# A change to a kernel

A Trainium2 kernel in Tile. Each change is traced through the code before it is run; then its result is given, and at the end why.

## The inputs

From the reference program:

~~~python
kernel_name = 'mk_adaln_d1_jaxref_r4_0a29e5'
_drawn_inputs = setup_inputs
def setup_inputs(seed: int=0):
    np.random.seed(seed)
    _w = jnp.asarray
    def _L0_attn_setup():
        import jax, jax.numpy as jnp
        import numpy as np
        B, C, L = (64, 128, 1024)
        key = jax.random.key(seed)
        x = jax.random.normal(key, (B, C, L), dtype=jnp.float32)
        return {'x': x}
    _L0_attn_in = _L0_attn_setup()
    def _L0_ffn_setup():
        import jax, jax.numpy as jnp
        import numpy as np
        D_MODEL = 1024
        D_FF = 2752
        key = jax.random.key(seed)
        k1, k2, k3, k4 = jax.random.split(key, 4)
        x = jax.random.normal(k1, (2, 512, D_MODEL), dtype=jnp.float32)
        W_gate = jax.random.normal(k2, (D_FF, D_MODEL), dtype=jnp.float32) * D_MODEL ** (-0.5)
        W_up = jax.random.normal(k3, (D_FF, D_MODEL), dtype=jnp.float32) * D_MODEL ** (-0.5)
        W_down = jax.random.normal(k4, (D_MODEL, D_FF), dtype=jnp.float32) * D_FF ** (-0.5)
        return {'x': x, 'W_gate': W_gate, 'W_up': W_up, 'W_down': W_down}
    _L0_ffn_in = _L0_ffn_setup()
    _L0_c = _w((lambda *s: np.random.randn(*s).astype(np.float32) * 0.05)(2, 1024))
    _L0_wmod = _w((lambda *s: np.random.randn(*s).astype(np.float32) * 0.05)(1024, 6 * 1024) * 1024 ** (-0.5))
    _d = {'L0_attn_x': _L0_attn_in['x'], 'L0_ffn_W_gate': _L0_ffn_in['W_gate'], 'L0_ffn_W_up': _L0_ffn_in['W_up'], 'L0_ffn_W_down': _L0_ffn_in['W_down'], 'L0_c': _L0_c, 'L0_wmod': _L0_wmod}
    _x0 = _d['L0_attn_x']
    _d['L0_attn_x'] = jax.random.normal(jax.random.fold_in(jax.random.key(seed), 1), (2, 2048, 1024), dtype=_x0.dtype)
    del _x0
    return _d
def setup_inputs(seed=0):
    import zlib
    import numpy as np
    out = dict(_drawn_inputs(seed))
    spreads = {}
    factors = {}
    for name, (base, spread) in spreads.items():
        noise = np.random.default_rng([zlib.crc32(name.encode()), seed]).standard_normal(out[name].shape)
        drawn = base * np.exp(spread * noise) if base else spread * noise
        out[name] = jnp.asarray(drawn.astype(out[name].dtype))
    for name, factor in factors.items():
        out[name] = (out[name] * factor).astype(out[name].dtype)
    return out
~~~

## The kernel

This version passes the check below. Parts that the changes do not touch are left out, as marked.

~~~python
from contextlib import ExitStack
import concourse.bass as bass
import concourse.tile as tile
from concourse import bass_isa, mybir
from concourse._compat import with_exitstack
from concourse.masks import make_identity
F32 = mybir.dt.float32
F16 = mybir.dt.float16
I32 = mybir.dt.int32
AF = mybir.ActivationFunctionType
ALU = mybir.AluOpType
AX = mybir.AxisListType
PSUM = bass.MemoryType.PSUM
DRAM = bass.MemoryType.DRAM
P = 128
D = 1024
KB = D // P
NTOK = 2048
NCH = NTOK // P
FF = 2752
NF = FF // P
FT = FF - NF * P
NP = NF // 2
KD = 20
KH = KD // 2
TU = 256
NU = NTOK // TU
EPS = 1e-5
KSC = 4096.0
BF16 = mybir.dt.bfloat16
GU_STEPS = (("X", 1), ("Y", 6), ("Z", 5), ("X", 2), ("Y", 7), ("Z", 3), ("Y", 4))
DN_STEPS = (("X", 1), ("Z", 5), ("Y", 6), ("X", 2), ("Y", 7), ("Z", 3), ("Y", 4))
PARTS = ((0, 0), (0, 1), (1, 0))
@with_exitstack
def adaln_kernel(ctx, tc, x, xT, wgp, wg20, wgl, wd, wd20, wd21, wmod, cT, out, nunits=NU):
    nc = tc.nc
    V, S, G, T, Q = nc.vector, nc.scalar, nc.gpsimd, nc.tensor, nc.sync
    const = ctx.enter_context(tc.tile_pool(name="const", bufs=1))
    small = ctx.enter_context(tc.tile_pool(name="small", bufs=2))
    tmp = ctx.enter_context(tc.tile_pool(name="tmp", bufs=2))
    evp = ctx.enter_context(tc.tile_pool(name="evp", bufs=2))
    wp = ctx.enter_context(tc.tile_pool(name="wp", bufs=5))
    dr = ctx.enter_context(tc.tile_pool(name="dr", bufs=1, space=DRAM))
    ps = ctx.enter_context(tc.tile_pool(name="ps", bufs=2, space=PSUM))
    def ct(shape, name, dt=F32):
        return const.tile(shape, dt, tag=name, name=name)
    big = ct([P, 3, KB * 2 * TU], "big")
    hbt = ct([P, 8 * 4 * TU], "hbt")
    H = ct([P, NF + 1, 2, TU], "H")
    rot = ct([P, 2 * KH * TU], "rot")
    hp = ct([P, 2, 2, 2 * TU], "hp", F16)
    wt = ct([P, 2, 2, KB, P], "wt", F16)
    bct = ct([P, 2, 2, TU], "bct")
    hb = hbt.bitcast(F16).rearrange("p (o h k c) -> p o h k c", o=8, h=2, k=4)
    rot16 = rot.bitcast(F16).rearrange("p (s h k c) -> p s h k c", s=2, h=2, k=KH)
    zt = big[:, 2].rearrange("p (k n c) -> p k n c", k=KB, n=2)
    flat = lambda t: t.rearrange("p a b -> p (a b)")
    def xtile(u):
        return big[:, u % 2].rearrange("p (k n c) -> p k n c", k=KB, n=2)
    ident = ct([P, P], "ident")
    make_identity(nc, ident)
    ones = ct([P, P], "ones")
# ... lines 63 to 65 left out
    def pow2_tail(pe, s, inv):
        r = small.tile([P, 1], F32, tag="p2r", name="p2r")
        V.reciprocal(r, pe)
        V.tensor_single_scalar(s, r, KSC, ALU.mult)
        V.tensor_single_scalar(inv, pe, 1.0 / KSC, ALU.mult)
    def pow2_from_sumsq(col, s, inv):
        a = small.tile([P, 1], F32, tag="p2a", name="p2a")
        G.partition_all_reduce(a, col, P, bass_isa.ReduceOp.max)
        b = small.tile([P, 1], F32, tag="p2b", name="p2b")
        V.tensor_single_scalar(b, a, 1e-30, ALU.max)
        c = small.tile([P, 1], I32, tag="p2c", name="p2c")
        V.tensor_scalar(c, b.bitcast(I32), 1, 0x7F800000, ALU.logical_shift_right, ALU.bitwise_and)
        d = small.tile([P, 1], I32, tag="p2d", name="p2d")
        V.tensor_single_scalar(d, c, 0x20000000, ALU.add)
        pow2_tail(d.bitcast(F32), s, inv)
    def sumsq(src, col):
        n = src.shape[-1] * (src.shape[-2] if src.ndim > 2 else 1)
        j = evp.tile([P, D], BF16, tag="junk", name="junk", bufs=1)
        p = src.shape[0]
        jv = j[0:p, 0:n]
        if src.ndim > 2:
            jv = jv.rearrange("p (a b) -> p a b", a=src.shape[1])
        S.activation(jv, src, AF.Square, accum_out=col)
    def rsqrt(dst, v, shape, pool, tag):
        s = pool.tile(shape, F32, tag=tag, name=tag + "s")
        S.activation(s, v, AF.Sqrt, bias=epst)
        n = shape[-1]
        for o in range(0, n, P):
            V.reciprocal(dst[:, o:min(n, o + P)], s[:, o:min(n, o + P)])
        V.scalar_tensor_tensor(s, v, EPS, dst, ALU.add, ALU.mult)
        V.tensor_tensor(s, s, dst, ALU.mult)
        V.tensor_scalar(s, s, -0.5, 1.5, ALU.mult, ALU.add)
        V.tensor_tensor(dst, dst, s, ALU.mult)
    def split(dst_hi, dst_lo, src, s, on_pool=False):
        if on_pool:
            G.tensor_scalar(dst_hi, src, s, 0.0, ALU.mult, ALU.add)
        else:
            S.activation(dst_hi, src, AF.Copy, scale=s)
        V.scalar_tensor_tensor(dst_lo, src, s, dst_hi, ALU.mult, ALU.subtract)
    csT = ct([P, KB, 2], "csT")
    Q.dma_start(csT, cT)
    S.activation(csT, csT, AF.Silu)
    nwm = [0]
    def mod_section(j):
        pm = [ps.tile([P, 512], F32, tag="Z", name=f"pm{j}_{h}") for h in range(2)]
        for kk in range(KB // 2):
            o = 4 * (nwm[0] % 5)
            nwm[0] += 1
            wm = H[:, o:o + 4].rearrange("p (k a) n c -> p k (a n c)", k=2)
            Q.dma_start(wm, wmod[2 * kk * P:(2 * kk + 2) * P, j * D:(j + 1) * D].rearrange("(k p) e -> p k e", p=P))
            for i in range(2):
                k = 2 * kk + i
                for h in range(2):
                    T.matmul(pm[h][0:2, :], csT[:, k, :], wm[:, i, h * 512:(h + 1) * 512],
                             start=k == 0, stop=k == KB - 1)
        row = [evp.tile([P, 512], F32, tag="ev", name=f"row{j}_{h}", bufs=3) for h in range(2)]
        for h in range(2):
            S.copy(row[h][0:2], pm[h][0:2, :])
        pt = ps.tile([P, KB, 2], F32, tag="X", name=f"pt{j}")
        for k in range(KB):
            T.transpose(pt[:, k, :], row[k // 4][0:2, (k % 4) * P:(k % 4 + 1) * P], ident[0:2, 0:2])
        m = ct([P, KB, 2], f"mod{j}")
        V.tensor_copy(m, pt)
        return m
    def gate(g):
        sg = small.tile([P, KB, 2], F32, tag="sg", name="sg")
        V.tensor_scalar(sg, g, 0.0, None, ALU.is_ge)
        V.tensor_scalar(sg, sg, 2.0, -1.0, ALU.mult, ALU.add)
        ab = small.tile([P, KB, 2], F32, tag="ab", name="ab")
        V.tensor_scalar(ab.bitcast(I32), g.bitcast(I32), 0x7FFFFFFF, None, ALU.bitwise_and)
        V.tensor_single_scalar(ab, ab, 0.25, ALU.max)
        V.tensor_tensor(g, ab, sg, ALU.mult)
    NG = NCH // 4
    mom0 = ct([P, KB, NG, 6], "mom0")
    s1 = ct([P, KB, NG], "s1")
    z11 = ct([P, KB, NG], "z11")
    z01 = ct([P, KB, NG], "z01")
    xnat = [v.rearrange("p (c e) -> p c e", c=4)
            for v in (hbt[:, 0:4 * D], hbt[:, 4 * D:8 * D], big[:, 1], rot[:, 0:4 * D])]
    stat = [dr.tile([2, 2, 4 * P], F32, tag=f"stat{g}", name=f"stat{g}") for g in range(NG)]
    mods = {}
    def load_group(g):
        xg = [xnat[2 * (g % 2) + n] for n in range(2)]
        for c in range(0, 4, 2):
            for n in range(2):
                t0 = (4 * g + c) * P
                Q.dma_start(xg[n][:, c:c + 2], x[n, t0:t0 + 2 * P, :].rearrange("(c p) e -> p c e", p=P))
        xgs[g] = xg
    xgs = {}
    def stats(g):
        xg = xgs[g]
        tok = small.tile([P, 2, 2, 4], F32, tag="tok", name="tok")
        for c0 in range(0, 4, 2):
            cc = slice(c0, c0 + 2)
            vv = small.tile([P, 2, 2], F32, tag="vv", name="vv")
            mv = small.tile([P, 2, 2], F32, tag="mv", name="mv")
            sm = small.tile([P, 2], F32, tag="sm", name="sm")
            for c in range(2):
                junk = evp.tile([P, D], BF16, tag="junk", name="junk", bufs=1)
                S.activation(junk, xg[1][:, c0 + c, :], AF.Copy, accum_out=sm[:, c:c + 1])
                st = small.tile([P, 2, 6], F32, tag="bst", name="bst")
                for h in range(2):
                    V.bn_stats(out=st[:, h, :], in_=xg[0][:, c0 + c, h * 512:(h + 1) * 512])
                V.bn_aggr(out=mv[:, c, :], in_=st)
            V.tensor_single_scalar(tok[:, 1, 1, cc], sm, -1.0 / D, ALU.mult)
            for c in range(2):
                junk = evp.tile([P, D], BF16, tag="junk", name="junk", bufs=1)
                S.activation(junk, xg[1][:, c0 + c, :], AF.Square, bias=tok[:, 1, 1, c0 + c:c0 + c + 1],
                             accum_out=sm[:, c:c + 1])
            V.tensor_single_scalar(tok[:, 1, 0, cc], mv[:, :, 0], -1.0, ALU.mult)
            V.tensor_copy(vv[:, 0], mv[:, :, 1])
            V.tensor_single_scalar(vv[:, 1], sm, 1.0 / D, ALU.mult)
            rg = small.tile([P, 4], F32, tag="rg", name="rg")
            rsqrt(rg, vv.rearrange("p n c -> p (n c)"), [P, 4], small, "rq")
            V.tensor_copy(tok[:, 0, :, cc], rg.rearrange("p (n c) -> p n c", n=2))
            for c in range(c0, c0 + 2):
                for n in range(2):
                    G.tensor_scalar(xg[n][:, c, :], xg[n][:, c, :], tok[:, 1, n, c:c + 1], tok[:, 0, n, c:c + 1],
                                    ALU.add, ALU.mult)
        p16 = ps.tile([P, P], F32, tag="st", name="p16")
        T.transpose(p16[0:16, :], tok.rearrange("p w n c -> p (w n c)"), ident)
        rows = evp.tile([P, 512], F32, tag="ev", name="rows", bufs=3)[0:16, 0:P]
        V.tensor_copy(rows, p16[0:16, :])
        Q.dma_start(stat[g].rearrange("w n (c p) -> (w n c) p", p=P), rows)
    def moments(g):
        xg = xgs[g]
        for k in range(KB):
            pz = [ps.tile([P, 512], F32, tag="XY"[n], name=f"pz{n}") for n in range(2)]
            for n in range(2):
                for c in range(4):
                    T.transpose(pz[n][:, c * P:(c + 1) * P], xg[n][:, c, k * P:(k + 1) * P], ident)
            V.bn_stats(out=mom0[:, k, g, :], in_=pz[0])
            z1 = evp.tile([P, 512], F32, tag="e1", name="z1")
            S.activation(z1, pz[1], AF.Copy, accum_out=s1[:, k, g:g + 1])
            sumsq(z1, z11[:, k, g:g + 1])
            pr = evp.tile([P, 512], F32, tag="sil", name="pr")
            V.tensor_tensor_reduce(pr, pz[0], z1, 1.0, 0.0, ALU.mult, ALU.add, accum_out=z01[:, k, g:g + 1])
# ... lines 203 to 206 left out
    inv_wd = ct([P, 5], "inv_wd")
    dgu = {(p, i): dr.tile([P, 2 * min(2, NF - 2 * p) * 4 * P], F16, tag=f"dgu{p}_{i}", name=f"dgu{p}_{i}")
           for p in range(NP + 1) for i in range(1, 8)}
    dgl = dr.tile([P, 2 * KB * P], F16, tag="dgl", name="dgl")
    dwd = {(m, i): dr.tile([P, 2 * KH * P], F16, tag=f"dwd{m}_{i}", name=f"dwd{m}_{i}")
           for m in range(4) for i in range(1, 8)}
    def wtile(n, name):
        return wp.tile([P, 2 * KH * P], F16, tag="w", name=name)[:, 0:n]
    def gu_src(p):
        return wgp[p] if p < NP else wg20
    ORDER = [i for _, i in GU_STEPS]
    PLAIN = {1: 0, 2: 1, 4: 3}
    AHEAD0, AHEAD1 = 3, 4
    def scale_of(sq, s, inv):
        c = small.tile([P, 1], F32, tag="sqc", name="sqc")
        V.tensor_reduce(c, sq, AX.X, ALU.max)
        pow2_from_sumsq(c, s, inv)
    def combine(q, i):
        a11, a12, a21, a22 = q
        if i == 6:
            G.tensor_tensor(a21, a11, a21, ALU.subtract)
            G.tensor_tensor(a22, a22, a21, ALU.subtract)
        if i == 5:
            G.tensor_tensor(a11, a22, a11, ALU.add)
        if i == 3:
            G.tensor_tensor(a12, a12, a22, ALU.subtract)
        return {3: a12, 5: a11, 6: a22, 7: a21}[i]
    class Pair:
        def __init__(self, p, slots):
            self.p, self.n = p, min(2, NF - 2 * p) * 4 * P
            self.q = [t[:, 0:self.n] for t in slots]
            self.s = s_gu[:, p:p + 1]
            self.sq = small.tile([P, 4], F32, tag="sqp", name="sqp", bufs=3)
            self.w = {}
        def load(self):
            for i in (0, 2, 3, 1):
                Q.dma_start(self.q[i], gu_src(self.p)[:, i])
        def sums(self, i):
            sumsq(self.q[i], self.sq[:, i:i + 1])
        def scale(self):
            scale_of(self.sq, self.s, inv_gu[:, self.p:self.p + 1])
            V.tensor_scalar(inv_f[:, self.p:self.p + 1], inv_gu[:, self.p:self.p + 1], mods["inv_h"], None, ALU.mult)
        def block(self, i):
            w = self.w[i] = wtile(2 * self.n, "wq")
            split(w[:, 0:self.n], w[:, self.n:], self.q[i], self.s, on_pool=i % 2 == 1)
            if i != 2:
                Q.dma_start(dgu[self.p, (1, 2, 0, 4)[i]], w)
        def operand(self, i):
            w = self.w[i] = wtile(2 * self.n, "wo")
            if i in PLAIN:
                Q.dma_start(w, dgu[self.p, i])
            else:
                split(w[:, 0:self.n], w[:, self.n:], combine(self.q, i), self.s)
                Q.dma_start(dgu[self.p, i], w)
    WDX, WDW = 2, 4
    P1, S1_ = 3, 2
    def four(base):
        return [base[:, i * D:(i + 1) * D] for i in range(4)]
    def ring(p):
        hpf = hp.rearrange("p a b c -> p (a b c)").bitcast(F32)
        at = lambda j: rot[:, j % 6 * D:(j % 6 + 1) * D] if j % 6 < 5 else hpf
        return [at(4 * p + j) for j in (0, 3, 1, 2)]
    def prep_wd():
        n = KH * P
        h = n // 2
        q = [rot[:, i * n:(i + 1) * n] for i in range(4)]
        wf = wt.rearrange("p a b c d -> p (a b c d)")
        place = [wf[:, i * n:(i + 1) * n] for i in range(3)] + [hp.rearrange("p a b c -> p (a b c)")[:, 0:n]]
        nh = 0
        for m in range(4):
            for i in range(4):
                Q.dma_start(q[i], wd[m][:, i])
            for _ in range(WDW):
                yield
            sq = small.tile([P, 8], F32, tag="sqd", name="sqd")
            for i in range(4):
                for g in range(2):
                    sumsq(q[i][:, g * h:(g + 1) * h], sq[:, 2 * i + g:2 * i + g + 1])
                if i % 2:
                    yield
            scale_of(sq, s_wd, inv_wd[:, m:m + 1])
            for i in (4, 1, 2, 6, 5, 7, 3):
                src = q[PLAIN[i]] if i in PLAIN else combine(q, i)
                for g in range(2):
                    w = place[nh % 4]
                    nh += 1
                    split(w[:, 0:h], w[:, h:n], src[:, g * h:(g + 1) * h], s_wd)
                    Q.dma_start(dwd[m, i][:, g * n:(g + 1) * n], w)
                yield
        r, r1 = rot[:, 0:D], rot[:, D:2 * D]
        V.memset(r1, 0.0)
        Q.dma_start(r, wd20)
        Q.dma_start(r1[0:FT], wd21)
        sq = small.tile([P, 2], F32, tag="sqt", name="sqt")
        for i, rr in enumerate((r, r1)):
            sumsq(rr, sq[:, i:i + 1])
        scale_of(sq, s_wd, inv_wd[:, 4:5])
        for i, rr in enumerate((r, r1)):
            ww = wt[:, i].rearrange("p h m c -> p h (m c)")
            split(ww[:, 0], ww[:, 1], rr, s_wd)
        yield
    def prep_left_over():
        r = zt.rearrange("p k n c -> p (k n c)")[:, 0:D]
        Q.dma_start(r, wgl)
        w = wtile(2 * D, "wl0")
        sq = small.tile([P, 1], F32, tag="sq1", name="sq1")
        sumsq(r, sq)
        s = small.tile([P, 1], F32, tag="swl", name="swl")
        pow2_from_sumsq(sq, s, inv_gu[:, NP + 1:NP + 2])
        V.tensor_scalar(inv_f[:, NP + 1:NP + 2], inv_gu[:, NP + 1:NP + 2], mods["inv_h"], None, ALU.mult)
        split(w[:, 0:D], w[:, D:], r, s)
        Q.dma_start(dgl, w)
        return w
    def mod_b():
        sb = mod_section(3)
        cb = mod_section(4)
        gb = mod_section(5)
        gate(gb)
        b1 = ct([P, KB, 2], "b1")
        V.tensor_single_scalar(b1, cb, 1.0, ALU.add)
        mx = small.tile([P, 2], F32, tag="mx", name="mx")
        V.tensor_reduce(mx[:, 0:1], b1.rearrange("p k n -> p (k n)"), AX.X, ALU.max, apply_absolute_value=True)
        V.tensor_reduce(mx[:, 1:2], sb.rearrange("p k n -> p (k n)"), AX.X, ALU.max, apply_absolute_value=True)
        V.scalar_tensor_tensor(mx[:, 0:1], mx[:, 0:1], 33.0, mx[:, 1:2], ALU.mult, ALU.add)
        ma = small.tile([P, 1], F32, tag="ma", name="ma")
        G.partition_all_reduce(ma, mx[:, 0:1], P, bass_isa.ReduceOp.max)
        V.tensor_single_scalar(ma, ma, 1e-15, ALU.max)
        pe = small.tile([P, 1], F32, tag="mpe", name="mpe")
        V.tensor_scalar(pe.bitcast(I32), ma.bitcast(I32), 0x7F800000, None, ALU.bitwise_and)
        sh = ct([P, 1], "sh")
        inv_h = ct([P, 1], "inv_h")
        pow2_tail(pe, sh, inv_h)
        V.tensor_scalar(b1, b1, sh, None, ALU.mult)
        V.tensor_scalar(sb, sb, sh, None, ALU.mult)
        mods.update(b1=b1, sb=sb, gb=gb, inv_h=inv_h)
    alpha = ct([P, 2, 2, KB], "alpha")
    beta = ct([P, 2, KB], "beta")
    def prep(u):
        xt, z = xtile(u), zt
        Q.dma_start(xt.rearrange("p k n c -> p (k n c)"), xT[u])
        Q.dma_start(bct, stat[u // 2][:, :, u % 2 * TU:(u % 2 + 1) * TU].partition_broadcast(P))
        E = V
        nb = [bct[:, i].rearrange("p n c -> p (n c)") for i in range(2)]
        f3 = lambda t: t.rearrange("p k n c -> p k (n c)")
        zf, xf = f3(z), f3(xt)
        for q in range(0, KB, 2):
            for k in range(q, q + 2):
                V.tensor_tensor(zf[:, k], xf[:, k], nb[1], ALU.add)
                V.tensor_tensor(zf[:, k], zf[:, k], nb[0], ALU.mult)
            yield
        new_acc = lambda: tmp.tile([P, 2 * TU], F32, tag="acc", name="acc", bufs=1)
        def total(acc):
            pm = ps.tile([P, 2 * TU], F32, tag="st", name="pst")
            T.matmul(pm, ones, acc, start=True, stop=True)
            return pm
        acc = new_acc()
        for q in range(KB):
            o = tmp.tile([P, 2, TU], F32, tag="o", name="o", bufs=3)
            for n in range(2):
                S.activation(o[:, n], z[:, q, 0], AF.Identity, scale=alpha[:, n, 0, q:q + 1], bias=beta[:, n, q:q + 1])
                V.scalar_tensor_tensor(o[:, n], z[:, q, 1], alpha[:, n, 1, q:q + 1], o[:, n], ALU.mult, ALU.add)
            E.tensor_tensor(xt[:, q], xt[:, q], o, ALU.add)
            if q:
                E.tensor_tensor(acc, xf[:, 0] if q == 1 else acc, xf[:, q], ALU.add)
            yield
        pm = total(acc)
        mean = tmp.tile([P, 2 * TU], F32, tag="r2", name="mean")
        S.copy(mean, pm)
        yield
        acc = new_acc()
        for q in range(KB):
            V.tensor_tensor(zf[:, q], xf[:, q], mean, ALU.subtract)
            if q == 0:
                S.activation(acc, zf[:, q], AF.Square)
            else:
                sq = tmp.tile([P, 2 * TU], F32, tag="o", name="sq", bufs=3)
                S.activation(sq, zf[:, q], AF.Square)
                E.tensor_tensor(acc, acc, sq, ALU.add)
            if q % 2:
                yield
        pv = total(acc)
        r2 = tmp.tile([P, 2 * TU], F32, tag="r2", name="r2")
        rsqrt(r2, pv, [P, 2 * TU], tmp, "r2")
        yield
        r2 = r2.rearrange("p (n c) -> p n c", n=2)
        for n in range(2):
            for q in range(KB):
                V.scalar_tensor_tensor(z[:, q, n], z[:, q, n], mods["b1"][:, q, n:n + 1], r2[:, n],
                                       ALU.mult, ALU.mult)
                S.activation(z[:, q, n], z[:, q, n], AF.Identity, bias=mods["sb"][:, q, n:n + 1])
                if q % 2:
                    yield
    def right_gu():
        b11, b12, b21, b22 = (zt[:, 4 * i:4 * i + 4, n] for i in range(2) for n in range(2))
        def op(i, src):
            S.copy(hb[:, i, 0], src)
            V.tensor_tensor(hb[:, i, 1], src, hb[:, i, 0], ALU.subtract)
        op(1, b11)
        V.tensor_tensor(b11, b12, b11, ALU.subtract)
        yield
        op(5, b11)
        V.tensor_tensor(b11, b22, b11, ALU.subtract)
        yield
        op(6, b11)
        op(2, b21)
        yield
        V.tensor_tensor(b21, b21, b11, ALU.subtract)
        op(0, b12)
        V.tensor_tensor(b12, b22, b12, ALU.subtract)
        yield
        op(7, b12)
        op(3, b22)
        yield
        op(4, b21)
        yield
    hb0 = hbt[:, 0:KB * 2 * TU].bitcast(F16).rearrange("p (h k c) -> p h k c", h=2, k=KB)
    def right_gu_plain():
        zf = zt.rearrange("p k n c -> p k (n c)")
        for k in range(0, KB, 2):
            kk = slice(k, k + 2)
            S.copy(hb0[:, 0, kk], zf[:, kk])
            V.tensor_tensor(hb0[:, 1, kk], zf[:, kk], hb0[:, 0, kk], ALU.subtract)
    def gu_plain(p, tick, asq):
        nf = min(2, NF - 2 * p)
        inv = inv_f[:, p:p + 1]
        pt = {(m, f): ps.tile([P, 2, TU], F32, tag="XYZ"[(4 * p + 2 * m + f) % 3], name=f"g{m}{f}")
              for m in range(2) for f in range(nf)}
        for i in range(4):
            m, kh = i // 2, i % 2
            w = pairs[p].w.pop(i).rearrange("p (h f k c) -> p h f k c", h=2, f=nf, k=4)
            for f in range(nf):
                for k in range(4):
                    for j, (wa, ha) in enumerate(PARTS):
                        T.matmul(pt[m, f].rearrange("p n c -> p (n c)"), w[:, wa, f, k], hb0[:, ha, 4 * kh + k],
                                 start=kh == 0 and k == 0 and j == 0, stop=kh == 1 and k == 3 and j == 2)
            if kh:
                for f in range(nf):
                    if m == 0:
                        sil = evp.tile([P, 2, TU], F32, tag="ev", name="silp", bufs=3)
                        S.activation(sil, pt[m, f], AF.Silu, scale=inv)
                        pt["s", f] = sil
                    else:
                        V.scalar_tensor_tensor(H[:, 2 * p + f], pt[m, f], inv, pt["s", f], ALU.mult, ALU.mult)
            tick(i)
        sumsq(H[:, 2 * p:2 * p + nf].rearrange("p f n c -> p (f n c)"), asq[:, p:p + 1])
    def run_gen(g):
        return next(g, 0) != 0
    gbw = ct([P, KB, 2], "gbw")
    gbt = ct([P, KB, 2], "gbt")
    def gu_pair(u, p, ws, asq, tick):
        nf = min(2, NF - 2 * p)
        acc = {a: ps.tile([P, 2, TU], F32, tag=a, name=f"p{a}") for a in "XYZ"}
        pt = {a: acc[a][:, 0:nf] for a in "XYZ"}
        inv = inv_f[:, p:p + 1]
        et = lambda tag, **kw: evp.tile([P, 2, TU], F32, tag=tag, name=tag, **kw)[:, 0:nf]
# ... lines 462 to 487 left out
                V.tensor_tensor(u2, pt["Z"], u2, ALU.add)
# ... lines 489 to 497 left out
    def gu_left_over(u, w, asq):
        pl = ps.tile([P, 2, TU], F32, tag="X", name="pl")
# ... lines 500 to 508 left out
        sl = evp.tile([P, 2, TU], F32, tag="sil", name="sil")
        up = evp.tile([P, 2, TU], F32, tag="ev", name="up", bufs=3)
# ... lines 511 to 515 left out
    def unit(u, side, nxt):
        xt = xtile(u)
        asq = small.tile([P, NP + 2], F32, tag="asq", name="asq")
        sc = [small.tile([P, 1], F32, tag=f"sA{i}", name=f"sA{i}") for i in range(2)]
        iv = [small.tile([P, 1], F32, tag=f"iA{i}", name=f"iA{i}") for i in range(2)]
        def close_scale(i, lo, hi):
            c = small.tile([P, 1], F32, tag="cm", name="cm")
            V.tensor_reduce(c, asq[:, lo:hi], AX.X, ALU.max)
            pow2_from_sumsq(c, sc[i], iv[i])
        hq = {(i, n): H[:, KH * i:KH * (i + 1), n] for i in range(2) for n in range(2)}
        b11, b12, b21, b22 = hq[0, 0], hq[0, 1], hq[1, 0], hq[1, 1]
        CH = ((0, 4), (4, 7), (7, 10))
        def right_dn(si):
            i = DN_STEPS[si][1]
            dst = rot16[:, si % 2]
            for lo, hi in CH:
                c = lambda t: t[:, lo:hi]
                if i == 5:
                    G.tensor_tensor(c(b11), c(b12), c(b11), ALU.subtract)
                if i == 6:
                    G.tensor_tensor(c(b11), c(b22), c(b11), ALU.subtract)
                if i == 7:
                    G.tensor_tensor(c(b12), c(b22), c(b12), ALU.subtract)
                if i == 4:
                    G.tensor_tensor(c(b21), c(b21), c(b11), ALU.subtract)
                src = c({1: b11, 5: b11, 6: b11, 2: b21, 7: b12, 3: b22, 4: b21}[i])
                split(dst[:, 0, lo:hi], dst[:, 1, lo:hi], src, sc[0])
        wd_gen = prep_wd()
        over = []
        for p in range(NP + 1):
            if u == 0:
                def tick(i):
                    build0(4 * p + i + 1 + AHEAD0)
                    if p + 2 <= NP and i == 3 - AHEAD0:
                        pairs[p + 2] = Pair(p + 2, four(big[:, 1 + p % 2]))
                        pairs[p + 2].load()
                    if p + 2 <= NP:
                        if 0 < i < 3:
                            pairs[p + 2].sums(2 * i - 2)
                            pairs[p + 2].sums(2 * i - 1)
                        if i == 3:
                            pairs[p + 2].scale()
                    if p:
                        run_gen(wd_gen)
                        if i % WDX == 0:
                            run_gen(wd_gen)
                    if p == NP:
                        if i == 0:
                            over.append(prep_left_over())
                        run_gen(side)
                gu_plain(p, tick, asq)
            elif u == 1:
                def tick(si):
                    build1(7 * p + si + 1 + AHEAD1)
                    if si == 0 and p + 1 <= NP:
                        pairs[p + 1] = Pair(p + 1, ring(p + 1))
                        pairs[p + 1].load()
                    if p >= P1 and si % S1_ == 0:
                        run_gen(side)
                gu_pair(u, p, pairs[p].w.pop, asq, tick)
            else:
                def ws(i):
                    n = 2 * min(2, NF - 2 * p) * 4 * P
                    w = wtile(n, f"w{p}_{i}")
                    Q.dma_start(w, dgu[p, i])
                    return w
                def tick(si):
                    if si % 3 == 0:
                        run_gen(side)
# ... lines 585 to 587 left out
        if u == 0:
            for _ in wd_gen:
                pass
            w = over[0]
        else:
            w = wtile(2 * D, "wl")
            Q.dma_start(w, dgl)
        right_dn(0)
        gu_left_over(u, w, asq)
        close_scale(1, NP, NP + 2)
        if u == 0:
            for m in range(KB):
                V.tensor_scalar(gbw[:, m], mods["gb"][:, m], inv_wd[:, m % 4:m % 4 + 1], None, ALU.mult)
            V.tensor_scalar(gbt, mods["gb"], inv_wd[:, 4:5], None, ALU.mult)
        cA = small.tile([P, KB, 2], F32, tag="cA", name="cA")
        cB = small.tile([P, KB, 2], F32, tag="cB", name="cB")
        V.tensor_scalar(cA, gbw, iv[0], None, ALU.mult)
        V.tensor_scalar(cB, gbt, iv[1], None, ALU.mult)
        acc = {(a, h): ps.tile([P, 2, TU], F32, tag=a, name=f"d{a}{h}") for a in "XYZ" for h in range(2)}
        def add_to(a, h, j, m, n):
            V.scalar_tensor_tensor(xt[:, m, n], acc[a, h][:, j], cA[:, m, n:n + 1], xt[:, m, n], ALU.mult, ALU.add)
        TO = {0: ("12", "21", "22"), 1: ("22",), 2: ("12",), 3: ("11",), 4: ("22",), 5: ("12",), 6: ("21",)}
        seen = set()
        for si, (a, i) in enumerate(DN_STEPS):
            if si + 1 < 7:
                right_dn(si + 1)
            else:
                for f in range(2):
                    n = FT if f else P
                    split(hp[0:n, f, 0], hp[0:n, f, 1], H[0:n, KD + f].rearrange("p n c -> p (n c)"), sc[1][0:n])
            for mm in range(4):
                h, j = mm // 2, mm % 2
                w = wtile(2 * KH * P, f"wd{i}_{mm}")
                Q.dma_start(w, dwd[mm, i])
                w = w.rearrange("p (g h k c) -> p g h k c", g=2, h=2, k=KH // 2)
                for k in range(KH):
                    for jj, (wa, ha) in enumerate(PARTS):
                        T.matmul(acc[a, h][:, j], w[:, k // 5, wa, k % 5], rot16[:, si % 2, ha, k], start=(a, h) not in seen,
                                 stop=k == KH - 1 and jj == 2, skip_group_check=True)
                        seen.add((a, h))
            for h in range(2):
                for to in TO[si]:
                    for j in range(2):
                        add_to(a, h, j, 2 * h + j + 4 * (to[0] == "2"), int(to[1] == "2"))
            if nxt is not None:
                if si < 4:
                    for _ in range(4):
                        run_gen(side)
                if si == 3:
                    for _ in side:
                        pass
                if si >= 4:
                    run_gen(nxt)
                    run_gen(nxt)
        if u == 0 and nxt is not None:
            pairs[0] = Pair(0, ring(0))
            pairs[0].load()
            for i in range(AHEAD1 + 1):
                build1(i)
        for m in range(KB):
            pB = ps.tile([P, 2 * TU], F32, tag="XZ"[m % 2], name="pB")
            for i in range(6):
                k, (wa, ha) = i // 3, PARTS[i % 3]
                n = FT if k else P
                T.matmul(pB, wt[0:n, k, wa, m, :], hp[0:n, k, ha, :], start=i == 0, stop=i == 5)
            for n in range(2):
                V.scalar_tensor_tensor(xt[:, m, n], pB[:, n * TU:(n + 1) * TU], cB[:, m, n:n + 1], xt[:, m, n],
                                       ALU.mult, ALU.add)
            if m % 2:
                Q.dma_start(out[u][:, m - 1:m + 1], xt[:, m - 1:m + 1].rearrange("p m n c -> p m (n c)"))
    def build0(g):
        if g // 4 <= NP:
            pairs[g // 4].block(g % 4)
    def build1(g):
        if g // 7 <= NP:
            pairs[g // 7].operand(ORDER[g % 7])
    pairs = {0: Pair(0, four(big[:, 1]))}
    mods[0] = mod_section(0)
    load_group(0)
    load_group(1)
    stats(0)
    g0 = prep(0)
    stats(1)
    moments(0)
    load_group(2)
    mods[1] = mod_section(1)
    stats(2)
    moments(1)
    load_group(3)
    stats(3)
    moments(2)
    for _ in range(4):
        next(g0)
    moments(3)
    mods[2] = mod_section(2)
    pairs[0].load()
    for i in range(4):
        pairs[0].sums(i)
    sa, ca, ga = mods[0], mods[1], mods[2]
    nk = lambda t: t.rearrange("p k n -> p n k")
    bn = lambda t: nk(t).unsqueeze(2).broadcast_to([P, 2, 2, KB])
# ... lines 689 to 691 left out
    V.tensor_single_scalar(a1, ca, 1.0, ALU.add)
    gate(ga)
    aa = nmk("aa")
    V.tensor_tensor(aa, bn(a1), bm(a1), ALU.mult)
# ... lines 696 to 704 left out
    for k in range(KB):
        V.bn_aggr(out=mv0[:, k, :], in_=mom0[:, k])
    V.tensor_single_scalar(Sz[:, :, 0], mv0[:, :, 0], float(NTOK), ALU.mult)
    V.tensor_tensor(Zz[:, 0, 0], mv0[:, :, 0], mv0[:, :, 0], ALU.mult)
# ... lines 709 to 723 left out
    V.tensor_tensor(mx, Zz[:, :, 0], Zz[:, :, 1], ALU.max)
    V.tensor_tensor(Zz, Zz, over_m(mx), ALU.subtract)
    S.activation(Zz, Zz, AF.Exp, scale=float(NTOK) ** -0.5)
    V.tensor_tensor(mx, Zz[:, :, 0], Zz[:, :, 1], ALU.add)
    V.reciprocal(mx, mx)
    V.tensor_tensor(Zz, Zz, over_m(mx), ALU.mult)
    V.tensor_tensor(Zz, Zz, eye, ALU.add)
    V.tensor_tensor(Zz, Zz, bn(ga), ALU.mult)
    V.tensor_tensor(alpha, Zz, bm(a1), ALU.mult)
    V.tensor_tensor(us, Zz, bm(sa), ALU.mult)
    V.tensor_tensor(beta, us[:, :, 0], us[:, :, 1], ALU.add)
    pairs[1] = Pair(1, four(rot))
    pairs[1].load()
    mod_b()
    pairs[0].scale()
    for i in range(AHEAD0 + 1):
        build0(i)
    for _ in g0:
        pass
    right_gu_plain()
    for i in range(4):
        pairs[1].sums(i)
    pairs[1].scale()
    for u in range(nunits):
        last = u + 1 == nunits
        unit(u, iter(()) if last else prep(u + 1), None if last else right_gu())
def layouts(L0_attn_x, L0_ffn_W_gate, L0_ffn_W_up, L0_ffn_W_down, L0_c, L0_wmod):
    import numpy as np
    A = np.ascontiguousarray
    x = A(L0_attn_x)
    n = NF * P
    gate = np.asarray(L0_ffn_W_gate)
    up = np.asarray(L0_ffn_W_up)
    down = np.asarray(L0_ffn_W_down)
    wm = np.stack([w[:n].reshape(NF, P, 2, 4, P).transpose(0, 4, 2, 3, 1) for w in (gate, up)], axis=2)
    wgp = A(wm[:2 * NP].reshape(NP, 2, P, 4, 4 * P).transpose(0, 2, 3, 1, 4).reshape(NP, P, 4, 8 * P))
    wg20 = A(wm[2 * NP].reshape(P, 4, 4 * P))
    wgl = A(np.concatenate([w[n:].reshape(FT, KB, P).transpose(2, 1, 0) for w in (gate, up)], axis=2).reshape(P, D))
    dT = down.T
    d6 = dT[:KD * P].reshape(2, KH, P, 2, 4, P).transpose(4, 2, 3, 0, 1, 5)
    return dict(
        x=x,
        xT=A(x.reshape(2, NU, TU, KB, P).transpose(1, 4, 3, 0, 2).reshape(NU, P, KB * 2 * TU)),
        wgp=wgp,
        wg20=wg20,
# ... lines 769 to 773 left out
        cT=A(np.asarray(L0_c).reshape(2, KB, P).transpose(2, 1, 0)),
    )
def kernel(**inputs):
# ... lines 777 to 781 left out
    for name, a in layouts(**{k: np.asarray(v) for k, v in inputs.items()}).items():
        arrays[f"in_{name}_dram"] = a
        args[name] = nc.dram_tensor(f"in_{name}_dram", a.shape, mybir.dt.from_np(a.dtype), kind="ExternalInput").ap()
    args["out"] = nc.dram_tensor("out_0_dram", (NU, P, KB, 2 * TU), F32, kind="ExternalOutput").ap()
# ... lines 786 to 792 left out
~~~

## The check

Each version is built for the chip and then run in the instruction-level simulator with its race detector on. The run must end, and the outputs must be finite and agree with the reference within bounds. A version can fail by a data race, a semaphore race, a deadlock, NaN or inf, wrong values, a read of memory that it has not written, or a refusal by the build. The simulator fills memory that was never written with NaN and refuses most reads of bytes that still belong to an earlier tile. Tile gives a tile its slot at its first write; tiles of one tag take their slots in the order in which the code first writes them, while other ready work may be reordered; a deadlock over slots is found when the kernel is built.

## Change 1, to the kernel above

~~~diff
--- before.py
+++ after.py
@@ -30,6 +30,7 @@
 BF16 = mybir.dt.bfloat16
 GU_STEPS = (("X", 1), ("Y", 6), ("Z", 5), ("X", 2), ("Y", 7), ("Z", 3), ("Y", 4))
 DN_STEPS = (("X", 1), ("Z", 5), ("Y", 6), ("X", 2), ("Y", 7), ("Z", 3), ("Y", 4))
+LAST = ((0, 0, 0, P), (0, 0, 1, P), (0, 1, 0, P), (1, 0, 0, P), (1, 1, 0, FT))
 PARTS = ((0, 0), (0, 1), (1, 0))
 @with_exitstack
 def adaln_kernel(ctx, tc, x, xT, wgp, wg20, wgl, wd, wd20, wd21, wmod, cT, out, nunits=NU):
@@ -102,31 +103,40 @@
         else:
             S.activation(dst_hi, src, AF.Copy, scale=s)
         V.scalar_tensor_tensor(dst_lo, src, s, dst_hi, ALU.mult, ALU.subtract)
-    csT = ct([P, KB, 2], "csT")
-    Q.dma_start(csT, cT)
-    S.activation(csT, csT, AF.Silu)
+    csT = ct([P, KB, 32], "csT")
+    V.memset(csT, 0.0)
+    craw = small.tile([P, KB, 2], F32, tag="craw", name="craw", bufs=1)
+    Q.dma_start(craw, cT)
+    S.activation(csT[:, :, 0:2], craw, AF.Silu)
+    sel = ct([P, 2, 2], "sel")
+    iv4 = ident.rearrange("p (a h c) -> p a h c", a=2, h=2)[:, :, :, 0:2]
+    V.tensor_tensor(sel, iv4[:, 0], iv4[:, 1], ALU.add)
     nwm = [0]
-    def mod_section(j):
-        pm = [ps.tile([P, 512], F32, tag="Z", name=f"pm{j}_{h}") for h in range(2)]
+    slots = [H[:, 4 * i:4 * i + 4].rearrange("p (k a) n c -> p k (a n c)", k=2) for i in range(5)]
+    slots.insert(3, wt.rearrange("p a b c d -> p (a b c d)").bitcast(F32).rearrange("p (k c) -> p k c", k=2))
+    def mod_section(j, slots, tag):
+        pm = ps.tile([P, 512], F32, tag=tag, name=f"pm{j}")
         for kk in range(KB // 2):
-            o = 4 * (nwm[0] % 5)
+            wm = slots[nwm[0] % len(slots)]
             nwm[0] += 1
-            wm = H[:, o:o + 4].rearrange("p (k a) n c -> p k (a n c)", k=2)
             Q.dma_start(wm, wmod[2 * kk * P:(2 * kk + 2) * P, j * D:(j + 1) * D].rearrange("(k p) e -> p k e", p=P))
             for i in range(2):
-                k = 2 * kk + i
                 for h in range(2):
-                    T.matmul(pm[h][0:2, :], csT[:, k, :], wm[:, i, h * 512:(h + 1) * 512],
-                             start=k == 0, stop=k == KB - 1)
-        row = [evp.tile([P, 512], F32, tag="ev", name=f"row{j}_{h}", bufs=3) for h in range(2)]
-        for h in range(2):
-            S.copy(row[h][0:2], pm[h][0:2, :])
-        pt = ps.tile([P, KB, 2], F32, tag="X", name=f"pt{j}")
-        for k in range(KB):
-            T.transpose(pt[:, k, :], row[k // 4][0:2, (k % 4) * P:(k % 4 + 1) * P], ident[0:2, 0:2])
-        m = ct([P, KB, 2], f"mod{j}")
-        V.tensor_copy(m, pt)
-        return m
+                    o = 32 * (2 * i + h)
+                    T.matmul(pm[o:o + 32], csT[:, 2 * kk + i], wm[:, i, h * 512:(h + 1) * 512],
+                             start=kk == 0, stop=kk == KB // 2 - 1, skip_group_check=True)
+            yield
+        row = evp.tile([P, 512], F32, tag="ev", name=f"row{j}", bufs=3)
+        S.copy(row, pm)
+        pt = ps.tile([P, KB // 2, 2, 2], F32, tag=tag, name=f"pt{j}")
+        for k in range(KB // 2):
+            T.matmul(pt[:, k], row[:, k * P:(k + 1) * P], sel, start=k == 0, stop=k == KB // 2 - 1,
+                     skip_group_check=True)
+        m = mods[j] = ct([P, KB, 2], f"mod{j}")
+        V.tensor_copy(m.rearrange("p (h k) n -> p k h n", h=2), pt)
+    def section(j):
+        for _ in mod_section(j, slots[0:4], "Z"):
+            pass
     def gate(g):
         sg = small.tile([P, KB, 2], F32, tag="sg", name="sg")
         V.tensor_scalar(sg, g, 0.0, None, ALU.is_ge)
@@ -136,7 +146,8 @@
         V.tensor_single_scalar(ab, ab, 0.25, ALU.max)
         V.tensor_tensor(g, ab, sg, ALU.mult)
     NG = NCH // 4
-    mom0 = ct([P, KB, NG, 6], "mom0")
+    hpf = hp.rearrange("p a b c -> p (a b c)").bitcast(F32)
+    mom0 = hpf[:, 0:KB * NG * 6].rearrange("p (k g s) -> p k g s", k=KB, g=NG)
     s1 = ct([P, KB, NG], "s1")
     z11 = ct([P, KB, NG], "z11")
     z01 = ct([P, KB, NG], "z01")
@@ -263,7 +274,6 @@
     def four(base):
         return [base[:, i * D:(i + 1) * D] for i in range(4)]
     def ring(p):
-        hpf = hp.rearrange("p a b c -> p (a b c)").bitcast(F32)
         at = lambda j: rot[:, j % 6 * D:(j % 6 + 1) * D] if j % 6 < 5 else hpf
         return [at(4 * p + j) for j in (0, 3, 1, 2)]
     def prep_wd():
@@ -304,6 +314,7 @@
         for i, rr in enumerate((r, r1)):
             ww = wt[:, i].rearrange("p h m c -> p h (m c)")
             split(ww[:, 0], ww[:, 1], rr, s_wd)
+        S.copy(wt[FT:P, 1, 0], wt[0:FT, 1, 0])
         yield
     def prep_left_over():
         r = zt.rearrange("p k n c -> p (k n c)")[:, 0:D]
@@ -318,10 +329,9 @@
         Q.dma_start(dgl, w)
         return w
     def mod_b():
-        sb = mod_section(3)
-        cb = mod_section(4)
-        gb = mod_section(5)
-        gate(gb)
+        section(3)
+        section(4)
+        sb, cb = mods[3], mods[4]
         b1 = ct([P, KB, 2], "b1")
         V.tensor_single_scalar(b1, cb, 1.0, ALU.add)
         mx = small.tile([P, 2], F32, tag="mx", name="mx")
@@ -338,7 +348,7 @@
         pow2_tail(pe, sh, inv_h)
         V.tensor_scalar(b1, b1, sh, None, ALU.mult)
         V.tensor_scalar(sb, sb, sh, None, ALU.mult)
-        mods.update(b1=b1, sb=sb, gb=gb, inv_h=inv_h)
+        mods.update(b1=b1, sb=sb, inv_h=inv_h)
     alpha = ct([P, 2, 2, KB], "alpha")
     beta = ct([P, 2, KB], "beta")
     def prep(u):
@@ -355,10 +365,11 @@
                 V.tensor_tensor(zf[:, k], zf[:, k], nb[0], ALU.mult)
             yield
         new_acc = lambda: tmp.tile([P, 2 * TU], F32, tag="acc", name="acc", bufs=1)
-        def total(acc):
-            pm = ps.tile([P, 2 * TU], F32, tag="st", name="pst")
-            T.matmul(pm, ones, acc, start=True, stop=True)
-            return pm
+        def total(acc, name):
+            t = tmp.tile([P, 2 * TU], F32, tag="r2", name=name)
+            G.partition_all_reduce(t, acc, P, bass_isa.ReduceOp.add)
+            S.activation(t, t, AF.Copy, scale=1.0 / D)
+            return t
         acc = new_acc()
         for q in range(KB):
             o = tmp.tile([P, 2, TU], F32, tag="o", name="o", bufs=3)
@@ -369,9 +380,8 @@
             if q:
                 E.tensor_tensor(acc, xf[:, 0] if q == 1 else acc, xf[:, q], ALU.add)
             yield
-        pm = total(acc)
-        mean = tmp.tile([P, 2 * TU], F32, tag="r2", name="mean")
-        S.copy(mean, pm)
+        yield
+        mean = total(acc, "mean")
         yield
         acc = new_acc()
         for q in range(KB):
@@ -384,7 +394,9 @@
                 E.tensor_tensor(acc, acc, sq, ALU.add)
             if q % 2:
                 yield
-        pv = total(acc)
+        yield
+        pv = total(acc, "var")
+        yield
         r2 = tmp.tile([P, 2 * TU], F32, tag="r2", name="r2")
         rsqrt(r2, pv, [P, 2 * TU], tmp, "r2")
         yield
@@ -396,6 +408,39 @@
                 S.activation(z[:, q, n], z[:, q, n], AF.Identity, bias=mods["sb"][:, q, n:n + 1])
                 if q % 2:
                     yield
+    def first_load():
+        Q.dma_start(big[:, 0], xT[0])
+        Q.dma_start(bct, stat[0][:, :, 0:TU].partition_broadcast(P))
+        for k in range(KB):
+            for i, op in ((1, ALU.add), (0, ALU.mult)):
+                G.tensor_tensor(zf0[:, k], xf0[:, k] if i else zf0[:, k], bct[:, i].rearrange("p n c -> p (n c)"), op)
+    def first_y():
+        x0 = xtile(0)
+        pm = ps.tile([P, 2 * TU], F32, tag="st", name="pmean")
+        for q in range(KB):
+            o = tmp.tile([P, 2, TU], F32, tag="o", name="o", bufs=3)
+            for n in range(2):
+                S.activation(o[:, n], zt[:, q, 0], AF.Identity, scale=alpha[:, n, 0, q:q + 1], bias=beta[:, n, q:q + 1])
+                V.scalar_tensor_tensor(o[:, n], zt[:, q, 1], alpha[:, n, 1, q:q + 1], o[:, n], ALU.mult, ALU.add)
+            (G if q % 3 == 1 else V).tensor_tensor(x0[:, q], x0[:, q], o, ALU.add)
+            T.matmul(pm, ones, xf0[:, q], start=q == 0, stop=q == KB - 1)
+        pv = ps.tile([P, 2 * TU], F32, tag="st", name="pvar")
+        for q in range(KB):
+            V.tensor_tensor(zf0[:, q], xf0[:, q], pm, ALU.subtract)
+            sq = tmp.tile([P, 2 * TU], F32, tag="o", name="sq", bufs=3)
+            S.activation(sq, zf0[:, q], AF.Square)
+            T.matmul(pv, ones, sq, start=q == 0, stop=q == KB - 1)
+        r2 = tmp.tile([P, 2 * TU], F32, tag="r2", name="r20")
+        rsqrt(r2, pv, [P, 2 * TU], tmp, "r2")
+        for q in range(KB):
+            for n in range(2):
+                V.scalar_tensor_tensor(zt[:, q, n], zt[:, q, n], mods["b1"][:, q, n:n + 1], r2[:, n * TU:(n + 1) * TU],
+                                       ALU.mult, ALU.mult)
+                S.activation(zt[:, q, n], zt[:, q, n], AF.Identity, bias=mods["sb"][:, q, n:n + 1])
+            S.copy(hb0[:, 0, q], zf0[:, q])
+            V.tensor_tensor(hb0[:, 1, q], zf0[:, q], hb0[:, 0, q], ALU.subtract)
+    zf0 = zt.rearrange("p k n c -> p k (n c)")
+    xf0 = xtile(0).rearrange("p k n c -> p k (n c)")
     def right_gu():
         b11, b12, b21, b22 = (zt[:, 4 * i:4 * i + 4, n] for i in range(2) for n in range(2))
         def op(i, src):
@@ -420,12 +465,6 @@
         op(4, b21)
         yield
     hb0 = hbt[:, 0:KB * 2 * TU].bitcast(F16).rearrange("p (h k c) -> p h k c", h=2, k=KB)
-    def right_gu_plain():
-        zf = zt.rearrange("p k n c -> p k (n c)")
-        for k in range(0, KB, 2):
-            kk = slice(k, k + 2)
-            S.copy(hb0[:, 0, kk], zf[:, kk])
-            V.tensor_tensor(hb0[:, 1, kk], zf[:, kk], hb0[:, 0, kk], ALU.subtract)
     def gu_plain(p, tick, asq):
         nf = min(2, NF - 2 * p)
         inv = inv_f[:, p:p + 1]
@@ -541,11 +580,17 @@
                 src = c({1: b11, 5: b11, 6: b11, 2: b21, 7: b12, 3: b22, 4: b21}[i])
                 split(dst[:, 0, lo:hi], dst[:, 1, lo:hi], src, sc[0])
         wd_gen = prep_wd()
+        gb_gen = mod_section(5, slots[4:6], "st")
         over = []
         for p in range(NP + 1):
             if u == 0:
                 def tick(i):
                     build0(4 * p + i + 1 + AHEAD0)
+                    if p == 1:
+                        next(gb_gen)
+                    if p == 2 and i == 0:
+                        next(gb_gen, 0)
+                        gate(mods[5])
                     if p + 2 <= NP and i == 3 - AHEAD0:
                         pairs[p + 2] = Pair(p + 2, four(big[:, 1 + p % 2]))
                         pairs[p + 2].load()
@@ -597,8 +642,8 @@
         close_scale(1, NP, NP + 2)
         if u == 0:
             for m in range(KB):
-                V.tensor_scalar(gbw[:, m], mods["gb"][:, m], inv_wd[:, m % 4:m % 4 + 1], None, ALU.mult)
-            V.tensor_scalar(gbt, mods["gb"], inv_wd[:, 4:5], None, ALU.mult)
+                V.tensor_scalar(gbw[:, m], mods[5][:, m], inv_wd[:, m % 4:m % 4 + 1], None, ALU.mult)
+            V.tensor_scalar(gbt, mods[5], inv_wd[:, 4:5], None, ALU.mult)
         cA = small.tile([P, KB, 2], F32, tag="cA", name="cA")
         cB = small.tile([P, KB, 2], F32, tag="cB", name="cB")
         V.tensor_scalar(cA, gbw, iv[0], None, ALU.mult)
@@ -615,6 +660,7 @@
                 for f in range(2):
                     n = FT if f else P
                     split(hp[0:n, f, 0], hp[0:n, f, 1], H[0:n, KD + f].rearrange("p n c -> p (n c)"), sc[1][0:n])
+                S.copy(hp[FT:P, 1, 0], hp[0:FT, 1, 1])
             for mm in range(4):
                 h, j = mm // 2, mm % 2
                 w = wtile(2 * KH * P, f"wd{i}_{mm}")
@@ -646,10 +692,8 @@
                 build1(i)
         for m in range(KB):
             pB = ps.tile([P, 2 * TU], F32, tag="XZ"[m % 2], name="pB")
-            for i in range(6):
-                k, (wa, ha) = i // 3, PARTS[i % 3]
-                n = FT if k else P
-                T.matmul(pB, wt[0:n, k, wa, m, :], hp[0:n, k, ha, :], start=i == 0, stop=i == 5)
+            for i, (k, wa, ha, n) in enumerate(LAST):
+                T.matmul(pB, wt[0:n, k, wa, m, :], hp[0:n, k, ha, :], start=i == 0, stop=i == len(LAST) - 1)
             for n in range(2):
                 V.scalar_tensor_tensor(xt[:, m, n], pB[:, n * TU:(n + 1) * TU], cB[:, m, n:n + 1], xt[:, m, n],
                                        ALU.mult, ALU.add)
@@ -661,28 +705,24 @@
     def build1(g):
         if g // 7 <= NP:
             pairs[g // 7].operand(ORDER[g % 7])
-    pairs = {0: Pair(0, four(big[:, 1]))}
-    mods[0] = mod_section(0)
+    pairs = {0: Pair(0, four(H[:, 12:20].rearrange("p a n c -> p (a n c)")))}
     load_group(0)
     load_group(1)
     stats(0)
-    g0 = prep(0)
+    section(0)
     stats(1)
     moments(0)
     load_group(2)
-    mods[1] = mod_section(1)
+    section(1)
     stats(2)
     moments(1)
     load_group(3)
     stats(3)
     moments(2)
-    for _ in range(4):
-        next(g0)
+    first_load()
+    section(2)
     moments(3)
-    mods[2] = mod_section(2)
     pairs[0].load()
-    for i in range(4):
-        pairs[0].sums(i)
     sa, ca, ga = mods[0], mods[1], mods[2]
     nk = lambda t: t.rearrange("p k n -> p n k")
     bn = lambda t: nk(t).unsqueeze(2).broadcast_to([P, 2, 2, KB])
@@ -732,15 +772,15 @@
     V.tensor_tensor(alpha, Zz, bm(a1), ALU.mult)
     V.tensor_tensor(us, Zz, bm(sa), ALU.mult)
     V.tensor_tensor(beta, us[:, :, 0], us[:, :, 1], ALU.add)
+    for i in range(4):
+        pairs[0].sums(i)
+    mod_b()
+    pairs[0].scale()
+    first_y()
+    for i in range(AHEAD0 + 1):
+        build0(i)
     pairs[1] = Pair(1, four(rot))
     pairs[1].load()
-    mod_b()
-    pairs[0].scale()
-    for i in range(AHEAD0 + 1):
-        build0(i)
-    for _ in g0:
-        pass
-    right_gu_plain()
     for i in range(4):
         pairs[1].sums(i)
     pairs[1].scale()
~~~

### Trace

1. The diff in order.
- `LAST`: new constant of five (k, wa, ha, n) tuples.
- `csT` becomes [P, 8, 32], zeroed, with Silu written to columns 0:2 from new `craw`; new `sel` is [P, 2, 2].
- `slots`: six weight buffers, H rows 0:12, then `wt`, then H rows 12:20.
- `mod_section`: now a generator with one `pm` bank in four 32-partition strips, then `pt` by matmul; `section` drains it.
- `mom0` moves into `hp`; `hpf` moves up.
- `prep_wd`: copies `wt[0:64]` to `wt[64:128]`.
- `mod_b`: drops section 5 and its gate.
- `prep`: `total` uses `G.partition_all_reduce` into a `tmp` tile tagged "r2"; extra yields.
- `first_load` and `first_y` replace `g0` and `right_gu_plain`.
- `unit`: `gb_gen` on tag "st", `mods[5]` for `gb`, a copy into `hp[64:128, 1, 0]`, and the last matmul loop over `LAST`.
- Main order: pair 0 sits in H rows 12:20; section, sums and load calls move.

2. `mod_section` partitions. `o = 32 * (2 * i + h)` gives 0, 32, 64, 96, each output 32 partitions because `csT[:, 2*kk+i]` has 32 columns. Does `start=kk == 0` from one strip wipe another's sum? The Trainium skill's PSUM page gives the cleared region as the bank times the quadrants written, so each strip clears only its own. Row 64i+32h+n holds the partial for sample n, and the other rows are exact zeros from the memset.

3. `sel[p, h, c]` is `ident[p, 32h+c] + ident[p, 64+32h+c]`, so `pt[:, k]` sums i=0 and i=1 for each (h, n). Only k=0 has `start`; for k=1..3 the columns are disjoint with clear bits, so they overwrite. The model column is h*512 + k*128, hence block 4h+k, and `"p (h k) n -> p k h n"` with h=2 matches. Values hold.

4. Slots. Sections 0 to 4 take 20 trips over `slots[0:4]`: H 0:4, 4:8, 8:12, `wt`. `wt` is 4096 fp16, 2048 fp32, viewed as [2, 1024]; sizes agree. Section 5 starts at nwm=20, and 20 % 2 = 0 gives H 12:16, then 16:20, and so on. Pair 0's quarters live there. Are they consumed first? `build0(0..3)` issues all four blocks of pair 0 before `unit`, and the section runs in ticks of p=1. H row 12 is written by `gu_plain` only at p=6. Those accesses follow in code order on one tile, which Tile orders.

5. `gb_gen`: p=1 calls `next` for i=0..3, one per kk. At p=2, i=0, `next(gb_gen, 0)` runs the tail, sets `mods[5]`, and the default absorbs the end. `gate` then runs once, well before `gbw` reads `mods[5]`. The generators of later units are never started. `mods` is assigned before any section is called.

6. `mom0` needs 8*4*6 = 192 of the 1024 fp32 in `hpf`. `bn_aggr` reads it before `prep_wd` writes `hp` through `place`, so nothing overlaps in code order.

7. `LAST`: full-K matmul (1, 0, 0, P) uses rows 64:128 of `wt[:, 1, 0]`, now the duplicated high weights, against rows 64:128 of `hp[:, 1, 0]`, now the low activations. That gives high*high + high*low; (1, 1, 0, 64) adds low*high. The three products of `PARTS` are intact, and both copies write the rows before the loop reads them.

8. `first_load`: i=1 adds `bct[:, 1]` to x, i=0 multiplies by `bct[:, 0]`, as `prep` does. All operands are SBUF, legal for GpSimd. `first_y` has two "st" tiles, `pmean` and `pvar`, in two buffers; each Vector op takes one PSUM input. Its `r20` and the `s` inside `rsqrt` are two "r2" tiles in two slots, while `pv` is in PSUM. This call can run.

9. `prep(u)` for u ≥ 1. Which tiles of tag "r2" are live together? `tmp` is created with `bufs=2`, and no "r2" tile overrides it. `total` does `t = tmp.tile([P, 2 * TU], F32, tag="r2", name=name)`, called for "mean" and then "var". After it come `r2 = tmp.tile(..., tag="r2", name="r2")` and `rsqrt(r2, pv, [P, 2 * TU], tmp, "r2")`, in which `s = pool.tile(shape, F32, tag=tag, ...)` is "r2" again.
First writes in order:
- mean: slot 0, by the all-reduce.
- var: slot 1.
- `s`: `S.activation(s, v, AF.Sqrt, bias=epst)`. Mean's last read is the q=7 subtraction, so slot 0 frees and `s` takes it.
- `r2`: `V.reciprocal(dst[:, o:...], s[:, o:...])` at o=0 needs a slot.

10. Can a slot free for `r2`? Slot 1 holds var, whose last reader is `V.scalar_tensor_tensor(s, v, EPS, dst, ALU.add, ALU.mult)`. That reads `dst`, which is `r2`, so it must follow the reciprocals. Slot 0 holds `s`, which the reciprocals read and the same later instruction rewrites. The reciprocal therefore waits for a release that depends on its own result. Reordering cannot help, because every edge is a data edge. Before the change `pv` was a PSUM tile of tag "st", leaving only `s` and `r2` in the tag once mean was done.

11. Is the path reached? `unit(0, ...)` receives `prep(1)` as `side`, since `nunits` is 8, and drains it at si=3 with `for _ in side: pass`. The `rsqrt` call is traced for certain.

12. Remaining places. `csT` grows by 960 bytes, while `mom0` gives back 768 bytes of its own; growth is small. `ones` is set in left-out lines, but the old `total` used its product directly as the mean, consistent with 1/D and with the new `scale=1.0 / D`. The changed lines in the partly shown functions are printed.

13. Weighing: modulation, slots, tail matmul and first-unit path hold on the printed lines. The one fault is certain on every schedule: var, `s` and `r2` must coexist in two "r2" slots. It should appear when the kernel is built, before any value is computed, as a slot deadlock in `prep(1)`.

Verdict before the run: it deadlocks (chance of passing: 3 in 100).

### Result

The version deadlocked.

~~~text
DeadlockException: Deadlock detected!
Tile r2_4272 (needed by I-4275, InstReciprocal from kernel.py::95) is waiting for a slot of tag 'r2' (without tag= or offset=, a tile's tag is its name) of pool 'tmp' (bufs=2); all of that tag's slots are held by r2s_4273, var_4269.
Tile wo_4877 (needed by I-4879, InstActivation from kernel.py::104) is waiting for a slot of tag 'w' of pool 'wp' (bufs=5); all of that tag's slots are held by wo_4756, wo_4758, wo_4764, wo_4769, wo_4771.
If the tiles on a line above must be live at the same time, raise bufs= for their tag or give some of them another tag.
  line 826, in kernel: with tile.TileContext(nc) as tc:
~~~

## Trying a fix

Steps 9 and 10 found this fault: `r2_4272` at I-4275 is the reciprocal's `r2`, and `r2s_4273` and `var_4269` are `s` and var. `wo_4877` is likely downstream: its five holders await matmuls that need this prep's result. Var needs a slot outside "r2".

~~~diff
--- before.py
+++ after.py
@@ -366,6 +366,6 @@
             yield
         new_acc = lambda: tmp.tile([P, 2 * TU], F32, tag="acc", name="acc", bufs=1)
-        def total(acc, name):
-            t = tmp.tile([P, 2 * TU], F32, tag="r2", name=name)
+        def total(acc, name, tag="r2", **kw):
+            t = tmp.tile([P, 2 * TU], F32, tag=tag, name=name, **kw)
             G.partition_all_reduce(t, acc, P, bass_isa.ReduceOp.add)
             S.activation(t, t, AF.Copy, scale=1.0 / D)
@@ -396,5 +396,5 @@
                 yield
         yield
-        pv = total(acc, "var")
+        pv = total(acc, "var", tag="o", bufs=3)
         yield
         r2 = tmp.tile([P, 2 * TU], F32, tag="r2", name="r2")
~~~

Var takes one of the three "o" slots, of the same size, once an earlier `sq` has been added into `acc`. Mean, `s` and `r2` then pass through two "r2" slots, and no space is added. No further "o" tile is written until the next `prep`, after `rsqrt` has read var. The five "w" holders should drain once `right_gu` gets its input. The remaining risk is a value or race fault that the deadlock hid. Chance of passing: 85 in 100.

The patched version passed the check.

The pass confirms that the slot cycle was the fault and that the waiting "w" tile followed from it; the patched version was not run on a chip. The patch cures the fault. As far as slots go, a third "r2" slot would also let the three coexist, but only if 2048 bytes more per partition were free. The patch gives up one of three "o" slots while `rsqrt` reads var.

## Why change 1 failed

Tiles that must be live together cannot exceed the `bufs` of their tag; the rule comes from the code and the message. Before the change the variance was a PSUM tile of tag "st", so it held no slot that the helper `rsqrt` needed. The repair puts var in a tag of equal tile size, whose earlier holders are released without anything that `rsqrt` writes.

On a chip. The build stops while the instructions are being ordered, so no program exists and nothing reaches a chip.

The trace in hindsight. The forecast was right. Steps 9 and 10 decided it, and both hold: they listed the first writes under tag "r2" and showed that the last reader of var needs the reciprocal's output.

Step 12 rested partly on left-out lines, namely the value put into `ones`. The deadlock settled the slot question alone. The patched version keeps the modulation strips, `sel`, `LAST`, `first_y` and the scale 1/D unchanged, and its pass bears them out together within the check's bounds, though no run tested any of them alone. The trace named no second fault, and none showed. It did not foresee the second line of the message, on tag "w", which went away with the first.

To carry over. When a change puts a result into a pool tag that a helper also uses, as here by moving it from PSUM into SBUF, count the tiles of that tag live at the helper's first write of each, and check whether the last reader of any holder needs the tile that waits.
